# A change to a kernel

A Trainium2 kernel in raw Bass. Each change is traced through the code before it is run; then its result is given, and at the end why.

## The inputs

From the reference program:

~~~python
kernel_name = 'mk_decoder_preln_d2_seqx_r8_e7a213'
~~~

The reference program's inputs, by name, type and shape:

~~~text
x: float32 [2, 512, 128]
ctx_1024: float32 [2, 77, 128]
mask_BxSxS2_bk1: bool [2, 512, 77]
mask_Bx1x1xS2_if1: int32 [2, 1, 1, 77]
L0_attn_W_in: float32 [384, 128]
L0_attn_W_out: float32 [128, 128]
L0_attn_W_g1: float32 [128, 128]
L0_attn_W_g2: float32 [128, 128]
L0_attn_ln_w: float32 [128]
L0_xattn_Wq: float32 [128, 128]
L0_xattn_bq: float32 [128]
L0_xattn_Wk: float32 [128, 128]
L0_xattn_bk: float32 [128]
L0_xattn_Wv: float32 [128, 128]
L0_xattn_bv: float32 [128]
L0_xattn_Wo: float32 [128, 128]
L0_xattn_bo: float32 [128]
L0_ffn_Wr: float32 [128, 8]
L0_ffn_br: float32 [8]
L0_ffn_W1: float32 [8, 128, 256]
L0_ffn_W3: float32 [8, 128, 256]
L0_ffn_W2: float32 [8, 256, 128]
L1_attn_Wq: float32 [128, 128]
L1_attn_bq: float32 [128]
L1_attn_Wk: float32 [128, 128]
L1_attn_bk: float32 [128]
L1_attn_Wv: float32 [128, 128]
L1_attn_bv: float32 [128]
L1_xattn_Wq: float32 [128, 128]
L1_xattn_bq: float32 [128]
L1_xattn_Wk: float32 [128, 128]
L1_xattn_bk: float32 [128]
L1_xattn_Wv: float32 [128, 128]
L1_xattn_bv: float32 [128]
L1_xattn_Wo: float32 [128, 128]
L1_xattn_bo: float32 [128]
L1_ffn_Wr: float32 [128, 8]
L1_ffn_W1: float32 [8, 128, 512]
L1_ffn_b1: float32 [8, 512]
L1_ffn_W2: float32 [8, 512, 128]
L1_ffn_b2: float32 [8, 128]
~~~

## The kernel

This version passes the check below. Parts that the changes do not touch are left out, as marked.

~~~python
from collections import namedtuple
from contextlib import ExitStack
import numpy as np
import concourse.bass as bass
from concourse import mybir
ALU = mybir.AluOpType
ACT = mybir.ActivationFunctionType
AX = mybir.AxisListType
F32 = mybir.dt.float32
BF16 = mybir.dt.bfloat16
U32 = mybir.dt.uint32
I32 = mybir.dt.int32
U8 = mybir.dt.uint8
B, S, D = 2, 512, 128
P = 128
TPB = S // P
NT = B * TPB
KEYS, H, HD = 77, 16, 8
HK = H * KEYS
NCH = -(-HK // P)
LASTR = HK - (NCH - 1) * P
NHC = 3
E0, I0 = 8, 256
C0 = I0 // P
E1, I1 = 8, 512
C1 = I1 // P
CAP = int(S / E1 * 1.25)
LEVELS = 8
EPS = 1e-5
BIG = 1024.0
HEADS_OF_BANK = (6, 6, 4)
HEAD_BASE = (0, 6, 12)
HLO = [min(P * c // KEYS, H - NHC) for c in range(NCH)]
XSCALE = float(HD) ** -0.5
ASCALE = float(D) ** -0.5
LN_X, LN_GLA, LN_X0, LN_F0, LN_ATT, LN_X1, LN_F1 = range(7)
LN_AT = {kb: n for n, kb in enumerate([
    (LN_X, 0), (LN_X, 1), (LN_GLA, 0), (LN_GLA, 1), (LN_X0, 0), (LN_X0, 1), (LN_F0, 0), (LN_F0, 1),
    (LN_ATT, 0), (LN_X1, 0), (LN_ATT, 1), (LN_X1, 1), (LN_F1, 0), (LN_F1, 1)])}
LN_BEFORE = [[LN_AT[LN_X0, 1] + 1 + (i > 6) for i in range(NT + 2)],
             [LN_AT[LN_ATT, 1] + 1 + (i > 3) + (i > 6) for i in range(NT + 2)]]
UNITS = [(b, e) for b in range(B) for e in range(E0)]
LEVEL_BANK = ((5, 6), (7, 4))
VREP_BANK = (3, 1)
A_TILES = ((0,), (1, 3), (2,))
A_COLS = (S, S, 2 * P)
A_PLACE = {0: (0, 0), 1: (1, 0), 3: (1, 3 * P), 2: (2, 0)}
def columns(*parts):
    at, out = 0, {}
    for name, n in parts:
        out[name] = (at, n)
        at += n
    return out, at
EARLY, EARLY_N = columns(("win", 3 * D), ("wg1", D), ("wg2", D), ("wout", D), ("lnw", 1), ("ident", P))
GLA_MASK_N = LEVELS * P
WORK, WORK_N = columns(
# ... lines 57 to 64 left out
HALF, HALF_N = columns(("ident", P), ("below", P), ("ones", P), ("future", P), ("maskout", HK))
def program(nc, x, early, glamask, work, half, padmask, keymask, keyrows, ffn0, ffn1, out):
    ctx = ExitStack()
    with ctx:
        def sb(name, shape, dt=F32):
            return ctx.enter_context(nc.sbuf_tensor(name, shape, dt))
        X = sb("X", [P, NT, D])
        N = sb("N", [P, NT, D])
        nT = sb("nT", [P, NT * P])
# ... lines 74 to 82 left out
        def wk(name, lo=0, n=None):
            at, size = WORK[name]
            return work_sb[:, at + lo:at + (size if n is None else lo + n)]
        def ea(name, lo=0, n=None):
            at, size = EARLY[name]
            return early_sb[:, at + lo:at + (size if n is None else lo + n)]
        def hf(name, rows=P):
            at, size = HALF[name]
            return half_sb[0:rows, at:at + size].bitcast(BF16)
# ... lines 92 to 118 left out
        heads = sb("heads", [P, H, HD])
        headsT = sb("headsT", [P, P])
# ... lines 121 to 124 left out
        two = sb("two", [P, 3, NT])
        sel = sb("sel", [P, 2, NT, E0])
        coef = sb("coef", [P, NT, E0])
# ... lines 128 to 145 left out
        bank = [ctx.enter_context(nc.psum_tensor(f"bank{i}", [P, 512], F32)) for i in range(8)]
# ... lines 147 to 159 left out
        s = namedtuple("Signals", names)(*[ctx.enter_context(nc.semaphore(n)) for n in names])
# ... lines 161 to 163 left out
        ident = ea("ident")
        def total(level, b):
            if level == 0:
                return seq(decay, b)
            at = sum(NT * P >> i for i in range(1, level))
            n = S >> level
            return totals[:, at + b * n:at + (b + 1) * n]
# ... lines 171 to 216 left out
            def add_bias(l, b):
                pool.wait_ge(s.normed, LN_AT[LN_X1 if l else LN_X0, b] + 1)
                xs = X[:, b * TPB:(b + 1) * TPB, :]
                bo = wk("bo1" if l else "bo0").rearrange("p (one d) -> p one d", one=1).broadcast_to([P, TPB, D])
                pool.tensor_tensor(xs, xs, bo, ALU.add).then_inc(s.x_bias, 1)
            def attention(b):
                pool.wait_ge(s.a_max, b + 1)
                pool.partition_all_reduce(gmax[:, b:b + 1], amax[:, b, 3:4], P, bass.bass_isa.ReduceOp.max).then_inc(s.a_gmax, 1)
                pool.wait_ge(s.a_sum, b + 1)
                pool.partition_all_reduce(gsum[:, b:b + 1], asum[:, b, 3:4], P, bass.bass_isa.ReduceOp.add).then_inc(s.a_gsum, 1)
# ... lines 227 to 241 left out
        def _(act):
            def ln_rstd(k, b):
                i = LN_AT[k, b]
                act.wait_ge(s.moments, i + 1)
                if i:
                    act.wait_ge(s.normed, i)
                act.activation(logvar[:, :], moments[:, :, 1], ACT.Ln, bias=tiny[:, 0:1]).then_inc(s.logvar, 1)
                act.wait_ge(s.logvar, i + 1)
                act.activation(rstd[:, :], logvar[:, :], ACT.Exp, scale=-0.5).then_inc(s.rstd, 1)
            def ln_out(k, b, scale=1.0):
                act.wait_ge(s.turned, LN_AT[k, b] + 1)
                act.activation(seq(nT, b), bank[7][:, :], ACT.Copy, scale=scale).then_inc(s.nT, 1)
            act.wait_ge(s.setup, 1)
            act.preload_act_table_set("natural_log_exp_and_others")
# ... lines 256 to 279 left out
            for b in range(B):
                ln_rstd(LN_GLA, b)
                ln_out(LN_GLA, b, scale=ea("lnw"))
            def query(l, b):
                act.wait_ge(s.q_mm, 2 * l + b + 1)
                act.activation(seq(qT, b), bank[5][:, :], ACT.Identity, bias=wk(f"bq{l}")).then_inc(s.qT_ready, 1)
            def attention(b, part):
                if part == 0:
                    act.wait_ge(s.a_qk, 2 * b + 1)
                    act.activation(seq(aqT, b), bank[5][:, :], ACT.Identity, bias=wk("abq")).then_inc(s.a_q, 1)
                elif part == 1:
                    act.wait_ge(s.a_qk, 2 * b + 2)
                    act.activation(seq(akT, b), bank[5][:, :], ACT.Identity, bias=wk("abk")).then_inc(s.a_k, 1)
                elif part < 5:
                    k = part - 2
                    act.wait_ge(s.a_score, 3 * b + k + 1)
                    act.copy(expo[:, b, k, 0:A_COLS[k]], bank[5][:, 0:A_COLS[k]]).then_inc(s.a_raw, 1)
                else:
                    act.wait_ge(s.a_gmax, b + 1)
                    act.mul(nmax[:, b:b + 1], gmax[:, b:b + 1], -ASCALE).then_inc(s.a_nmax, 1)
                    act.wait_ge(s.a_nmax, b + 1)
                    for k, n in enumerate(A_COLS):
                        act.activation(expo[:, b, k, 0:n], expo[:, b, k, 0:n], ACT.Exp, bias=nmax[:, b:b + 1],
                                       scale=ASCALE, accum_out=asum[:, b, k:k + 1]).then_inc(s.a_exp, 1)
            def router_exp(b):
                cf = coef[:, b * TPB:(b + 1) * TPB, :]
                act.wait_ge(s.b_shift, b + 1)
                act.activation(cf, cf, ACT.Exp).then_inc(s.b_exp, 1)
            def cross(l):
                for i in range(NT + 2):
                    if i >= 2:
                        g = l * NT + i - 2
                        act.wait_ge(s.hT, g + 1)
                        act.activation(headsT[:, :], bank[7][:, 0:P], ACT.Identity, bias=wk(f"bv{l}")).then_inc(s.hT_ready, 1)
                    if 1 <= i <= NT:
                        g = l * NT + i - 1
                        if g:
                            act.wait_ge(s.pv, g)
                        for k in range(3):
                            act.wait_ge(s.pT, 3 * g + k + 1)
                            pt = bank[3 + (3 * g + k) % 2]
                            if k < 2:
                                act.copy(ptT[:, 4 * k:4 * k + 4, :].rearrange("p c q -> p (c q)"), pt[:, :]).then_inc(s.pT_ready, 1)
                            else:
                                act.copy(ptT[:, 8, :], pt[:, 0:P])
                                act.copy(ptT[0:LASTR, 9, :], pt[0:LASTR, P:2 * P]).then_inc(s.pT_ready, 1)
                    if i < NT:
                        g = l * NT + i
                        act.wait_ge(s.probs_ready, 3 * g + 3)
                        act.activation(probs[:, g % 2, :], probs[:, g % 2, :], ACT.Exp, scale=XSCALE).then_inc(s.exp_ready, 1)
                    if l == 0:
                        if i == 1:
                            ln_rstd(LN_X0, 1)
                            ln_out(LN_X0, 1)
                            query(0, 1)
                        if i == 6:
                            ln_rstd(LN_F0, 0)
                            ln_out(LN_F0, 0)
                    else:
                        if i == 0:
                            attention(1, 0)
                            attention(1, 1)
                        if i == 1:
                            for part in range(2, 5):
                                attention(1, part)
                        if i == 2:
                            attention(1, 5)
                        if i == 3:
                            ln_rstd(LN_X1, 1)
                            ln_out(LN_X1, 1)
                            query(1, 1)
                        if i == 6:
                            ln_rstd(LN_F1, 0)
                            ln_out(LN_F1, 0)
                        if i == 8:
                            router_exp(0)
            ln_rstd(LN_X0, 0)
            ln_out(LN_X0, 0)
            query(0, 0)
            cross(0)
            act.wait_ge(s.diff, 1)
            act.activation(two[:, 1, 0:TPB], two[:, 0, 0:TPB], ACT.Exp).then_inc(s.ediff, 1)
            ln_rstd(LN_F0, 1)
            ln_out(LN_F0, 1)
            act.wait_ge(s.diff, 2)
            act.activation(two[:, 1, TPB:NT], two[:, 0, TPB:NT], ACT.Exp).then_inc(s.ediff, 1)
            for i in range(len(UNITS)):
                for u in range(C0 * i, C0 * i + C0):
                    act.wait_ge(s.gu, u + 1)
                    if u >= 2:
                        act.wait_ge(s.hid, u - 1)
                    act.activation(gact[:, u % 2, :], bank[2 * (u % 2)][:, :], ACT.Silu).then_inc(s.act, 1)
                if i == E0 + 1:
                    act.preload_act_table_set("natural_log_exp_and_others")
                    ln_rstd(LN_ATT, 0)
                    ln_out(LN_ATT, 0)
                if i == E0 + 2:
                    attention(0, 0)
                    attention(0, 1)
                if i == E0 + 3:
                    for part in range(2, 5):
                        attention(0, part)
                if i == E0 + 4:
                    attention(0, 5)
                if i == E0 + 6:
                    act.preload_act_table_set("natural_log_exp_and_others")
                    ln_rstd(LN_X1, 0)
                    ln_out(LN_X1, 0)
                if i == E0 + 7:
                    query(1, 0)
            act.preload_act_table_set("natural_log_exp_and_others")
            ln_rstd(LN_ATT, 1)
            ln_out(LN_ATT, 1)
            cross(1)
            ln_rstd(LN_F1, 1)
            ln_out(LN_F1, 1)
            def dispatched(b):
                for hf_ in range(2):
                    act.wait_ge(s.xd, 2 * b + hf_ + 1)
                    act.copy(xd[:, 4 * hf_:4 * hf_ + 4, b, :],
                             bank[hf_][:, 0:4 * CAP].rearrange("p (e c) -> p e c", e=4)).then_inc(s.xd_ready, 1)
            def weights_turned(b):
                for e in range(E1):
                    act.wait_ge(s.dpT, b * E1 + e + 1)
                    act.copy(dpT[:, b, e, :], bank[2 + e % 2][0:CAP, :]).then_inc(s.dpT_ready, 1)
# ... lines 405 to 410 left out
        def _(dve):
            def ln_moments(k, b, src):
                i = LN_AT[k, b]
                if i:
                    dve.wait_ge(s.normed, i)
                for j in range(TPB):
                    last = dve.bn_stats(stats[:, j, :], src[:, b * TPB + j, :])
                last.then_inc(s.stats, 1)
                dve.wait_ge(s.stats, i + 1)
                for j in range(TPB):
                    last = dve.bn_aggr(moments[:, j, :], stats[:, j, :])
                last.then_inc(s.moments, 1)
            def ln_norm(k, b, src):
                i = LN_AT[k, b]
                dve.wait_ge(s.rstd, i + 1)
                if i:
                    dve.wait_ge(s.turned, i)
                for j in range(TPB):
                    last = dve.tensor_scalar(N[:, b * TPB + j, :], src[:, b * TPB + j, :], moments[:, j, 0:1],
                                             rstd[:, j:j + 1], ALU.subtract, ALU.mult)
                last.then_inc(s.normed, 1)
            def ln(k, b, src):
                ln_moments(k, b, src)
                ln_norm(k, b, src)
# ... lines 435 to 524 left out
            def router(k, b):
                n = B * k + b
                tb = slice(b * TPB, (b + 1) * TPB)
                dve.wait_ge(s.r_mm, n + 1)
                lg = bank[5][:, 0:TPB * E0].rearrange("p (j e) -> p j e", j=TPB)
                if k == 0:
                    dve.tensor_tensor(logits[:, tb, :], lg, wk("br0").rearrange("p (one e) -> p one e", one=1).broadcast_to([P, TPB, E0]),
                                      ALU.add).then_inc(s.logit, 1)
                else:
                    dve.tensor_copy(logits[:, tb, :], lg).then_inc(s.logit, 1)
                dve.wait_ge(s.logit, n + 1)
                for j in range(TPB):
                    last = dve.max(top[:, b * TPB + j, :], logits[:, b * TPB + j, :])
                last.then_inc(s.top, 1)
                dve.wait_ge(s.top, n + 1)
                if k == 0:
                    dve.tensor_tensor(two[:, 0, tb], top[:, tb, 1], top[:, tb, 0], ALU.subtract).then_inc(s.diff, 1)
                else:
                    dve.tensor_tensor(coef[:, tb, :], logits[:, tb, :], top[:, tb, 0:1].broadcast_to([P, TPB, E1]),
                                      ALU.subtract).then_inc(s.b_shift, 1)
                for j in range(TPB):
                    last = dve.max_index(topi[:, b * TPB + j, :], top[:, b * TPB + j, :], logits[:, b * TPB + j, :])
                last.then_inc(s.topi, 1)
                dve.wait_ge(s.topi, n + 1)
                dve.tensor_copy(topf[:, tb, :], topi[:, tb, 0:2]).then_inc(s.topf, 1)
                dve.wait_ge(s.topf, n + 1)
                ex = wk("experts").rearrange("p (one e) -> p one e", one=1).broadcast_to([P, TPB, E0])
                for r in range(2):
                    last = dve.tensor_tensor(sel[:, r, tb, :], ex, topf[:, tb, r:r + 1].broadcast_to([P, TPB, E0]), ALU.is_equal)
                last.then_inc(s.eq1, 1)
                dve.wait_ge(s.eq1, n + 1)
            def softmax_two(b):
                tb = slice(b * TPB, (b + 1) * TPB)
                dve.wait_ge(s.ediff, b + 1)
                dve.tensor_scalar(two[:, 2, tb], two[:, 1, tb], 1.0, None, ALU.add).then_inc(s.one, 1)
                dve.wait_ge(s.one, b + 1)
                dve.reciprocal(two[:, 0, tb], two[:, 2, tb]).then_inc(s.w1, 1)
                dve.wait_ge(s.w1, b + 1)
                dve.tensor_tensor(two[:, 2, tb], two[:, 0, tb], two[:, 1, tb], ALU.mult).then_inc(s.w2, 1)
                dve.wait_ge(s.w2, b + 1)
                for r, w in ((0, 0), (1, 2)):
                    last = dve.tensor_tensor(sel[:, r, tb, :], sel[:, r, tb, :],
                                             two[:, w, tb].rearrange("p (j one) -> p j one", one=1).broadcast_to([P, TPB, E0]), ALU.mult)
                last.then_inc(s.coef_p, 1)
                dve.wait_ge(s.coef_p, b + 1)
                dve.tensor_tensor(coef[:, tb, :], sel[:, 0, tb, :], sel[:, 1, tb, :], ALU.add).then_inc(s.coef, 1)
            def chosen(b):
                tb = slice(b * TPB, (b + 1) * TPB)
                dve.tensor_tensor(selh[:, tb, :], sel[:, 0, tb, :], sel[:, 1, tb, :], ALU.add).then_inc(s.selh, 1)
# ... lines 574 to 594 left out
            def attention(b, part):
                if part == 0:
                    dve.wait_ge(s.a_v, b + 1)
                    dve.tensor_tensor(av_sb[:, b * TPB:(b + 1) * TPB, :], bank[5][:, :].rearrange("p (j d) -> p j d", j=TPB),
                                      wk("abv").rearrange("p (one d) -> p one d", one=1).broadcast_to([P, TPB, D]),
                                      ALU.add).then_inc(s.av_ready, 1)
                elif part == 1:
                    for k, n in enumerate(A_COLS):
                        dve.wait_ge(s.a_raw, 3 * b + k + 1)
                        dve.tensor_reduce(amax[:, b, k:k + 1], expo[:, b, k, 0:n], AX.X, ALU.max).then_inc(s.a_pmax, 1)
                    dve.wait_ge(s.a_pmax, 3 * b + 3)
                    dve.tensor_reduce(amax[:, b, 3:4], amax[:, b, 0:3], AX.X, ALU.max).then_inc(s.a_max, 1)
                elif part == 2:
                    dve.wait_ge(s.a_exp, 3 * b + 3)
                    dve.tensor_reduce(asum[:, b, 3:4], asum[:, b, 0:3], AX.X, ALU.add).then_inc(s.a_sum, 1)
                else:
                    dve.wait_ge(s.a_gsum, b + 1)
                    dve.reciprocal(rtot[:, b:b + 1], gsum[:, b:b + 1]).then_inc(s.a_rtot, 1)
                    dve.wait_ge(s.a_rtot, b + 1)
                    dve.wait_ge(s.a_pv, b + 1)
                    xs = X[:, b * TPB:(b + 1) * TPB, :].rearrange("p j d -> p (j d)")
                    dve.scalar_tensor_tensor(out=xs, in0=bank[5][:, :], scalar=rtot[:, b:b + 1], in1=xs,
                                             op0=ALU.mult, op1=ALU.add).then_inc(s.x_att, 1)
            def cross(l):
                for i in range(NT + 2):
                    if i < NT:
# ... lines 621 to 623 left out
                        for k, (n, h0) in enumerate(zip(HEADS_OF_BANK, HEAD_BASE)):
                            dve.wait_ge(s.score, 3 * g + k + 1)
                            sc = bank[k][:, 0:n * KEYS].rearrange("p (h k) -> p h k", h=n)
                            dve.tensor_reduce(rowmax[:, h0:h0 + n], sc, AX.X, ALU.max).then_inc(s.rmax, 1)
                            dve.wait_ge(s.rmax, 3 * g + k + 1)
                            dve.tensor_tensor(
# ... lines 630 to 632 left out
                    if 1 <= i <= NT:
                        g = l * NT + i - 1
                        dve.wait_ge(s.pv, g + 1)
                        pvv = bank[6][:, 0:H * (HD + 1)].rearrange("p (h f) -> p h f", h=H)
                        if g:
                            dve.wait_ge(s.heads_r, g)
                        dve.reciprocal(rsum[:, :], pvv[:, :, HD]).then_inc(s.rsum_r, 1)
                        dve.wait_ge(s.rsum_r, g + 1)
                        if g:
                            dve.wait_ge(s.hT, g)
                        dve.tensor_tensor(heads[:, :, :], pvv[:, :, 0:HD],
                                          rsum[:, :].rearrange("p (h one) -> p h one", one=1).broadcast_to([P, H, HD]),
                                          ALU.mult).then_inc(s.heads_r, 1)
                    if i >= 2:
                        g = l * NT + i - 2
                        dve.wait_ge(s.wo, g + 1)
                        dve.wait_ge(s.x_bias, B * l + (i - 2) // TPB + 1)
                        dve.tensor_tensor(X[:, i - 2, :], X[:, i - 2, :], bank[7][:, P:2 * P], ALU.add).then_inc(s.x_res, 1)
                    if l == 0:
                        if i == 0:
# ... lines 653 to 656 left out
                        if i == 5:
                            dve.wait_ge(s.x_res, TPB)
                            ln_moments(LN_F0, 0, X)
                        if i == 6:
                            ln_norm(LN_F0, 0, X)
                        if i == 7:
                            router(0, 0)
                    else:
                        if i == 0:
                            attention(1, 0)
                        if i == 1:
                            attention(1, 1)
                        if i == 2:
                            attention(1, 2)
                            attention(1, 3)
                            dve.wait_ge(s.x_att, B)
                            ln_moments(LN_X1, 1, X)
                        if i == 3:
                            ln_norm(LN_X1, 1, X)
                        if i == 5:
                            dve.wait_ge(s.x_res, NT + TPB)
                            ln_moments(LN_F1, 0, X)
                        if i == 6:
                            ln_norm(LN_F1, 0, X)
                        if i == 7:
                            router(1, 0)
                            chosen(0)
            cross(0)
            softmax_two(0)
            dve.wait_ge(s.x_res, NT)
            ln(LN_F0, 1, X)
            router(0, 1)
            softmax_two(1)
            dve.wait_ge(s.coef, B)
            for i in range(len(UNITS) + 1):
                if i < len(UNITS):
                    for c in range(C0):
# ... lines 694 to 705 left out
                        last = dve.scalar_tensor_tensor(out=X[:, t, :], in0=bank[4][:, j * P:(j + 1) * P],
                                                        scalar=coef[:, t, e:e + 1], in1=X[:, t, :], op0=ALU.mult, op1=ALU.add)
                    last.then_inc(s.x_ffn, 1)
                if i == E0:
                    dve.wait_ge(s.x_ffn, E0)
                    ln_moments(LN_ATT, 0, X)
                if i == E0 + 1:
                    ln_norm(LN_ATT, 0, X)
                if i == E0 + 2:
                    attention(0, 0)
                if i == E0 + 3:
                    attention(0, 1)
                if i == E0 + 4:
                    attention(0, 2)
                if i == E0 + 5:
                    attention(0, 3)
                    dve.wait_ge(s.x_att, 1)
                    ln_moments(LN_X1, 0, X)
                if i == E0 + 6:
                    ln_norm(LN_X1, 0, X)
            dve.wait_ge(s.x_ffn, len(UNITS))
            ln(LN_ATT, 1, X)
            cross(1)
            dve.wait_ge(s.x_res, 2 * NT)
            ln_moments(LN_F1, 1, X)
            softmax_all(0)
# ... lines 732 to 735 left out
            for e in range(E1 + 1):
# ... lines 737 to 746 left out
                if e >= 1:
                    for b in range(B):
# ... lines 749 to 752 left out
                        dve.tensor_tensor(y1[:, (e - 1) % 2, b, :], bank[4 + b][0:CAP, 0:D],
                                          wk("b2", (e - 1) * D, D)[0:CAP, :], ALU.add).then_inc(s.y_ready, 1)
            for b in range(B):
                dve.wait_ge(s.comb, E1 + b)
# ... lines 757 to 759 left out
        def _(pe):
            def mm(o, l, r, start=True, stop=True, **kw):
                return pe.matmul(o, lhsT=l, rhs=r, start=start, stop=stop, **kw)
            def ln(k, b, residuals=0):
                i = LN_AT[k, b]
                pe.wait_ge(s.normed, i + 1)
                if i:
                    pe.wait_ge(s.nT, i)
                if residuals:
                    pe.wait_ge(s.x_res, residuals)
                for j in range(TPB):
                    last = pe.transpose(bank[7][:, j * P:(j + 1) * P], N[:, b * TPB + j, :], ident)
                last.then_inc(s.turned, 1)
            def turned(k, b):
                pe.wait_ge(s.nT, LN_AT[k, b] + 1)
            pe.wait_ge(s.early_in, 16)
            ln(LN_X, 0)
            for b in range(B):
                turned(LN_X, b)
                if b:
                    pe.wait_ge(s.k_ready, b)
                mm(bank[1][:, :], ea("win", 2 * D, D), seq(nT, b)).then_inc(s.p_lg, 1)
                if b:
                    pe.wait_ge(s.q_ready, b)
                mm(bank[0][:, :], ea("win", D, D), seq(nT, b)).then_inc(s.p_q, 1)
                if b:
                    pe.wait_ge(s.g1_ready, b)
# ... lines 787 to 857 left out
            for b in range(B):
# ... lines 859 to 862 left out
                last.then_inc(s.p_out, 1)
            def query(l, b):
                turned(LN_X1 if l else LN_X0, b)
                mm(bank[5][:, :], wk(f"wq{l}"), seq(nT, b)).then_inc(s.q_mm, 1)
            def router(l, b):
                turned(LN_F1 if l else LN_F0, b)
                for j in range(TPB):
                    last = mm(bank[5][:, j * E0:(j + 1) * E0], tile(nT, b * TPB + j), wk(f"wr{l}"))
                last.then_inc(s.r_mm, 1)
            def attention(b, part):
                if part == 0:
                    turned(LN_ATT, b)
                    mm(bank[5][:, :], wk("aq"), seq(nT, b)).then_inc(s.a_qk, 1)
                elif part == 1:
                    pe.wait_ge(s.a_q, b + 1)
                    mm(bank[5][:, :], wk("ak"), seq(nT, b)).then_inc(s.a_qk, 1)
                elif part == 2:
                    pe.wait_ge(s.a_k, b + 1)
                    for j in range(TPB):
                        last = mm(bank[5][:, j * P:(j + 1) * P], tile(nT, b * TPB + j), wk("av"))
                    last.then_inc(s.a_v, 1)
                elif part < 6:
                    k = part - 3
                    if k == 0:
                        pe.wait_ge(s.av_ready, b + 1)
                    else:
                        pe.wait_ge(s.a_raw, 3 * b + k)
                    for kt in A_TILES[k]:
                        at, n, q0 = A_PLACE[kt][1], S - kt * P, b * S + kt * P
                        o = bank[5][:, at:at + n]
                        mm(o[:, 0:P], tile(akT, b * TPB + kt), aqT[:, q0:q0 + P], stop=False)
                        last = mm(o[:, 0:P], hf("ident"), hf("future"), start=False)
                        if n > P:
                            last = mm(o[:, P:n], tile(akT, b * TPB + kt), aqT[:, q0 + P:q0 + n])
                    last.then_inc(s.a_score, 1)
                else:
                    pe.wait_ge(s.a_exp, 3 * b + 3)
                    for j in range(TPB):
                        for kt in range(j + 1):
                            k, at = A_PLACE[kt]
                            c = at + (j - kt) * P
                            last = mm(bank[5][:, j * P:(j + 1) * P], expo[:, b, k, c:c + P], av_sb[:, b * TPB + kt, :],
                                      start=(kt == 0), stop=(kt == j))
                    last.then_inc(s.a_pv, 1)
            def cross(l):
                for i in range(NT + 2):
# ... lines 909 to 918 left out
                            mm(o, tile(qT, i), kblk[:, l, b, cols], stop=False)
                            mT = tile(maskT0, i) if l == 0 else maskT1[:, b, :]
                            mm(o, mT, hf("maskout", KEYS)[:, cols], start=False).then_inc(s.score, 1)
                    if i >= 2:
                        g = l * NT + i - 2
                        pe.wait_ge(s.heads_r, g + 1)
                        if g:
                            pe.wait_ge(s.x_res, g)
                        pe.wait_ge(s.nT, LN_BEFORE[l][i])
                        pe.transpose(bank[7][:, 0:P], heads[:, :, :].rearrange("p h f -> p (h f)"), ident).then_inc(s.hT, 1)
                    if 1 <= i <= NT:
                        g, b = l * NT + i - 1, (i - 1) // TPB
                        pe.wait_ge(s.exp_ready, g + 1)
                        for k in range(3):
                            n = 3 * g + k
                            if n >= 2:
                                pe.wait_ge(s.pT_ready, n - 1)
                            for c in range(4 * k, min(4 * k + 4, NCH)):
                                rows = P if c < NCH - 1 else LASTR
                                last = pe.transpose(bank[3 + n % 2][0:rows, (c % 4) * P:(c % 4 + 1) * P],
                                                    probs[:, g % 2, c * P:c * P + rows], ident)
                            last.then_inc(s.pT, 1)
                        if g:
                            pe.wait_ge(s.heads_r, g)
                        for c in range(NCH):
                            if c % 4 == 0:
# ... lines 945 to 947 left out
                            last = mm(bank[6][:, lo:lo + NHC * (HD + 1)], ptT[0:rows, c, :],
                                      vblk[0:rows, l, b, c * NHC:(c + 1) * NHC, :].rearrange("p h f -> p (h f)"),
                                      start=(c == 0), stop=(c == NCH - 1), skip_group_check=True)
                        last.then_inc(s.pv, 1)
                    if i >= 2:
                        g = l * NT + i - 2
                        pe.wait_ge(s.hT_ready, g + 1)
                        mm(bank[7][:, P:2 * P], headsT[:, :], wk(f"wo{l}")).then_inc(s.wo, 1)
                    done = l * NT + max(i - 1, 0)
                    if l == 0:
                        if i == 1:
                            ln(LN_X0, 1, done)
                            query(0, 1)
                        if i == 6:
                            ln(LN_F0, 0, done)
                            router(0, 0)
                    else:
                        if i == 0:
                            for part in range(3):
                                attention(1, part)
                        if i == 1:
                            for part in range(3, 6):
                                attention(1, part)
                        if i == 2:
                            attention(1, 6)
                        if i == 3:
                            ln(LN_X1, 1, done)
                            query(1, 1)
                        if i == 6:
                            ln(LN_F1, 0, done)
                            router(1, 0)
                        if i == 8:
                            positions(0)
            def positions(b):
                pe.wait_ge(s.selh, b + 1)
                for j in range(TPB):
                    for i in range(j + 1):
                        last = mm(bank[5][:, j * E1:(j + 1) * E1], hf("below") if i == j else hf("ones"), selh[:, b * TPB + i, :],
                                  start=(i == 0), stop=(i == j))
                last.then_inc(s.pos, 1)
# ... lines 988 to 996 left out
            for i in range(len(UNITS) + 1):
# ... lines 998 to 1003 left out
                        for m in range(2):
                            last = mm(bank[2 * (u % 2) + m][:, :], ffn0_sb[:, e, m, c * P:(c + 1) * P], seq(nT, b))
                        last.then_inc(s.gu, 1)
                if i == 0:
                    ln(LN_F0, 1, NT)
                    pe.wait_ge(s.logit, 1)
                    router(0, 1)
                if i >= 1:
                    b, e = UNITS[i - 1]
                    pe.wait_ge(s.hid, C0 * i)
                    if i >= 2:
                        pe.wait_ge(s.x_ffn, i - 1)
                    for j in range(TPB):
                        for c in range(C0):
                            last = mm(bank[4][:, j * P:(j + 1) * P], hid[:, (i - 1) % 2, c, j * P:(j + 1) * P],
                                      ffn0_sb[:, e, 2, c * P:(c + 1) * P], start=(c == 0), stop=(c == C0 - 1))
                    last.then_inc(s.down, 1)
                if i == E0 + 1:
                    ln(LN_ATT, 0)
                    pe.wait_ge(s.logit, 2)
                if i == E0 + 2:
                    for part in range(3):
                        attention(0, part)
                if i == E0 + 3:
                    for part in range(3, 6):
                        attention(0, part)
                if i == E0 + 4:
                    attention(0, 6)
                if i == E0 + 6:
                    ln(LN_X1, 0)
                if i == E0 + 7:
                    query(1, 0)
            ln(LN_ATT, 1)
            cross(1)
            ln(LN_F1, 1, 2 * NT)
            def dispatch(b):
                pe.wait_ge(s.disp, (b + 1) * TPB)
                for half_ in range(2):
                    if b:
                        pe.wait_ge(s.xd_ready, half_ + 1)
                    for j in range(TPB):
                        t = b * TPB + j
                        last = mm(bank[half_][:, 0:4 * CAP], N[:, t, :],
                                  disp[:, t, 4 * half_:4 * half_ + 4, :].rearrange("p e c -> p (e c)"), start=(j == 0), stop=(j == TPB - 1))
                    last.then_inc(s.xd, 1)
            def turn_weights(b):
                pe.wait_ge(s.wdisp, (b + 1) * TPB)
                for e in range(E1):
                    n = b * E1 + e
                    if n >= 2:
                        pe.wait_ge(s.dpT_ready, n - 1)
                    for j in range(TPB):
                        last = pe.transpose(bank[2 + e % 2][0:CAP, j * P:(j + 1) * P], wdisp[:, b * TPB + j, e, :], ident)
                    last.then_inc(s.dpT, 1)
            pe.wait_ge(s.slot, 1)
            router(1, 1)
            dispatch(0)
            pe.wait_ge(s.logit, 4)
            positions(1)
            turn_weights(0)
# ... lines 1064 to 1096 left out
def constants():
# ... lines 1098 to 1102 left out
        key, query = r[:, None] // seg, r[None, :] // seg
# ... lines 1104 to 1111 left out
    def put(name, a):
        at, n = HALF[name]
        half[:a.shape[0], at:at + n] = a
# ... lines 1115 to 1118 left out
    put("maskout", np.tile(-1e18 * np.eye(KEYS), (1, H)))
    return levels.reshape(P, -1), head, rows.reshape(P, -1), both, (half.view(np.uint32) >> 16).astype(np.uint16)
def kernel(**a):
# ... lines 1122 to 1127 left out
    def pack(index, total, values):
        out = np.zeros((P, total), np.float32)
        for name, (at, n) in index.items():
            out[:, at:at + n] = values[name]
        return out
# ... lines 1133 to 1135 left out
    ctxT = [np.tile(a["ctx_1024"][b].T, (1, 3)) for b in range(B)]
# ... lines 1137 to 1160 left out
    args = [nc.dram_tensor(f"in_{n}", v.shape, mybir.dt.from_np(v.dtype), kind="ExternalInput").ap() for n, v in arrays.items()]
    out = nc.dram_tensor("out", (B, S, D), F32, kind="ExternalOutput").ap()
# ... lines 1163 to 1166 left out
~~~

## The check

Each version is built for the chip and then run in the instruction-level simulator with its race detector on. The run must end, and the outputs must be finite and agree with the reference within bounds. A version can fail by a data race, a semaphore race, a deadlock, NaN or inf, wrong values, a read of memory that it has not written, or a refusal by the build. The simulator fills memory that was never written with NaN and refuses most reads of bytes that still belong to an earlier tile.

## Change 1, to the kernel above

~~~diff
--- before.py
+++ after.py
@@ -307,15 +307,29 @@
                 act.activation(cf, cf, ACT.Exp).then_inc(s.b_exp, 1)
             def cross(l):
                 for i in range(NT + 2):
-                    if i >= 2:
-                        g = l * NT + i - 2
-                        act.wait_ge(s.hT, g + 1)
-                        act.activation(headsT[:, :], bank[7][:, 0:P], ACT.Identity, bias=wk(f"bv{l}")).then_inc(s.hT_ready, 1)
-                    if 1 <= i <= NT:
-                        g = l * NT + i - 1
-                        if g:
-                            act.wait_ge(s.pv, g)
-                        for k in range(3):
+                    if l == 0:
+                        if i == 2:
+                            ln_out(LN_X0, 1)
+                        if i == 3:
+                            query(0, 1)
+                        if i == 7:
+                            ln_out(LN_F0, 0)
+                    else:
+                        if i == 1:
+                            attention(1, 2)
+                        if i == 2:
+                            attention(1, 4)
+                        if i == 7:
+                            ln_out(LN_F1, 0)
+                    for k in range(3):
+                        if k == 2 and i >= 2:
+                            g = l * NT + i - 2
+                            act.wait_ge(s.hT, g + 1)
+                            act.activation(headsT[:, :], bank[7][:, 0:P], ACT.Identity, bias=wk(f"bv{l}")).then_inc(s.hT_ready, 1)
+                        if 1 <= i <= NT:
+                            g = l * NT + i - 1
+                            if g and k == 0:
+                                act.wait_ge(s.pv, g)
                             act.wait_ge(s.pT, 3 * g + k + 1)
                             pt = bank[3 + (3 * g + k) % 2]
                             if k < 2:
@@ -328,29 +342,25 @@
                         act.wait_ge(s.probs_ready, 3 * g + 3)
                         act.activation(probs[:, g % 2, :], probs[:, g % 2, :], ACT.Exp, scale=XSCALE).then_inc(s.exp_ready, 1)
                     if l == 0:
-                        if i == 1:
+                        if i == 0:
                             ln_rstd(LN_X0, 1)
-                            ln_out(LN_X0, 1)
-                            query(0, 1)
-                        if i == 6:
+                        if i == 5:
                             ln_rstd(LN_F0, 0)
-                            ln_out(LN_F0, 0)
-                    else:
+                    if l == 1:
+                        if i == 5:
+                            ln_rstd(LN_F1, 0)
                         if i == 0:
+                            ln_out(LN_ATT, 1)
                             attention(1, 0)
                             attention(1, 1)
                         if i == 1:
-                            for part in range(2, 5):
-                                attention(1, part)
+                            attention(1, 3)
                         if i == 2:
                             attention(1, 5)
                         if i == 3:
                             ln_rstd(LN_X1, 1)
                             ln_out(LN_X1, 1)
                             query(1, 1)
-                        if i == 6:
-                            ln_rstd(LN_F1, 0)
-                            ln_out(LN_F1, 0)
                         if i == 8:
                             router_exp(0)
             ln_rstd(LN_X0, 0)
@@ -360,36 +370,45 @@
             act.wait_ge(s.diff, 1)
             act.activation(two[:, 1, 0:TPB], two[:, 0, 0:TPB], ACT.Exp).then_inc(s.ediff, 1)
             ln_rstd(LN_F0, 1)
-            ln_out(LN_F0, 1)
-            act.wait_ge(s.diff, 2)
-            act.activation(two[:, 1, TPB:NT], two[:, 0, TPB:NT], ACT.Exp).then_inc(s.ediff, 1)
             for i in range(len(UNITS)):
                 for u in range(C0 * i, C0 * i + C0):
                     act.wait_ge(s.gu, u + 1)
                     if u >= 2:
                         act.wait_ge(s.hid, u - 1)
                     act.activation(gact[:, u % 2, :], bank[2 * (u % 2)][:, :], ACT.Silu).then_inc(s.act, 1)
-                if i == E0 + 1:
+                    if (i, u % C0) == (E0 + 2, 0):
+                        attention(0, 0)
+                    if (i, u % C0) == (E0 + 2, 1):
+                        attention(0, 1)
+                    if (i, u % C0) == (E0 + 3, 0):
+                        attention(0, 2)
+                    if (i, u % C0) == (E0 + 3, 1):
+                        attention(0, 3)
+                    if (i, u % C0) == (E0 + 4, 0):
+                        attention(0, 4)
+                    if (i, u % C0) == (E0 + 6, 1):
+                        ln_out(LN_X1, 0)
+                    if (i, u % C0) == (E0 + 7, 1):
+                        query(1, 0)
+                if i == 1:
+                    ln_out(LN_F0, 1)
+                if i == 2:
+                    act.preload_act_table_set("natural_log_exp_and_others")
+                    act.wait_ge(s.diff, 2)
+                    act.activation(two[:, 1, TPB:NT], two[:, 0, TPB:NT], ACT.Exp).then_inc(s.ediff, 1)
+                if i == E0:
                     act.preload_act_table_set("natural_log_exp_and_others")
                     ln_rstd(LN_ATT, 0)
+                if i == E0 + 1:
                     ln_out(LN_ATT, 0)
-                if i == E0 + 2:
-                    attention(0, 0)
-                    attention(0, 1)
-                if i == E0 + 3:
-                    for part in range(2, 5):
-                        attention(0, part)
                 if i == E0 + 4:
+                    act.preload_act_table_set("natural_log_exp_and_others")
                     attention(0, 5)
-                if i == E0 + 6:
+                if i == E0 + 5:
                     act.preload_act_table_set("natural_log_exp_and_others")
                     ln_rstd(LN_X1, 0)
-                    ln_out(LN_X1, 0)
-                if i == E0 + 7:
-                    query(1, 0)
             act.preload_act_table_set("natural_log_exp_and_others")
             ln_rstd(LN_ATT, 1)
-            ln_out(LN_ATT, 1)
             cross(1)
             ln_rstd(LN_F1, 1)
             ln_out(LN_F1, 1)
@@ -659,35 +678,31 @@
                             ln_moments(LN_F0, 0, X)
                         if i == 6:
                             ln_norm(LN_F0, 0, X)
-                        if i == 7:
+                        if i == 8:
                             router(0, 0)
                     else:
                         if i == 0:
                             attention(1, 0)
-                        if i == 1:
+                        if i == 2:
                             attention(1, 1)
-                        if i == 2:
+                        if i == 3:
                             attention(1, 2)
                             attention(1, 3)
                             dve.wait_ge(s.x_att, B)
-                            ln_moments(LN_X1, 1, X)
-                        if i == 3:
-                            ln_norm(LN_X1, 1, X)
+                            ln(LN_X1, 1, X)
                         if i == 5:
                             dve.wait_ge(s.x_res, NT + TPB)
                             ln_moments(LN_F1, 0, X)
                         if i == 6:
                             ln_norm(LN_F1, 0, X)
-                        if i == 7:
+                        if i == 8:
                             router(1, 0)
                             chosen(0)
             cross(0)
             softmax_two(0)
             dve.wait_ge(s.x_res, NT)
             ln(LN_F0, 1, X)
-            router(0, 1)
-            softmax_two(1)
-            dve.wait_ge(s.coef, B)
+            dve.wait_ge(s.coef, 1)
             for i in range(len(UNITS) + 1):
                 if i < len(UNITS):
                     for c in range(C0):
@@ -706,22 +721,25 @@
                         last = dve.scalar_tensor_tensor(out=X[:, t, :], in0=bank[4][:, j * P:(j + 1) * P],
                                                         scalar=coef[:, t, e:e + 1], in1=X[:, t, :], op0=ALU.mult, op1=ALU.add)
                     last.then_inc(s.x_ffn, 1)
+                if i == 2:
+                    router(0, 1)
+                if i == 3:
+                    softmax_two(1)
+                    dve.wait_ge(s.coef, B)
                 if i == E0:
                     dve.wait_ge(s.x_ffn, E0)
                     ln_moments(LN_ATT, 0, X)
-                if i == E0 + 1:
                     ln_norm(LN_ATT, 0, X)
                 if i == E0 + 2:
                     attention(0, 0)
-                if i == E0 + 3:
+                if i == E0 + 4:
                     attention(0, 1)
-                if i == E0 + 4:
+                if i == E0 + 5:
                     attention(0, 2)
-                if i == E0 + 5:
                     attention(0, 3)
                     dve.wait_ge(s.x_att, 1)
                     ln_moments(LN_X1, 0, X)
-                if i == E0 + 6:
+                if i == E0 + 5:
                     ln_norm(LN_X1, 0, X)
             dve.wait_ge(s.x_ffn, len(UNITS))
             ln(LN_ATT, 1, X)
@@ -919,17 +937,43 @@
                             mm(o, tile(qT, i), kblk[:, l, b, cols], stop=False)
                             mT = tile(maskT0, i) if l == 0 else maskT1[:, b, :]
                             mm(o, mT, hf("maskout", KEYS)[:, cols], start=False).then_inc(s.score, 1)
-                    if i >= 2:
-                        g = l * NT + i - 2
-                        pe.wait_ge(s.heads_r, g + 1)
-                        if g:
-                            pe.wait_ge(s.x_res, g)
-                        pe.wait_ge(s.nT, LN_BEFORE[l][i])
-                        pe.transpose(bank[7][:, 0:P], heads[:, :, :].rearrange("p h f -> p (h f)"), ident).then_inc(s.hT, 1)
-                    if 1 <= i <= NT:
-                        g, b = l * NT + i - 1, (i - 1) // TPB
-                        pe.wait_ge(s.exp_ready, g + 1)
-                        for k in range(3):
+                    done = l * NT + max(i - 2, 0)
+                    if l == 0:
+                        if i == 2:
+                            ln(LN_X0, 1, done)
+                        if i == 3:
+                            query(0, 1)
+                        if i == 7:
+                            ln(LN_F0, 0, done)
+                        if i == 8:
+                            router(0, 0)
+                    else:
+                        if i == 0:
+                            ln(LN_ATT, 1)
+                            for part in range(3):
+                                attention(1, part)
+                        if i == 1:
+                            attention(1, 3)
+                        if i == 2:
+                            attention(1, 5)
+                        if i == 3:
+                            attention(1, 6)
+                        if i == 7:
+                            ln(LN_F1, 0, done)
+                        if i == 8:
+                            router(1, 0)
+                    for k in range(3):
+                        if k == 2 and i >= 2:
+                            g = l * NT + i - 2
+                            pe.wait_ge(s.heads_r, g + 1)
+                            if g:
+                                pe.wait_ge(s.x_res, g)
+                            pe.wait_ge(s.nT, LN_BEFORE[l][i])
+                            pe.transpose(bank[7][:, 0:P], heads[:, :, :].rearrange("p h f -> p (h f)"), ident).then_inc(s.hT, 1)
+                        if 1 <= i <= NT:
+                            g, b = l * NT + i - 1, (i - 1) // TPB
+                            if k == 0:
+                                pe.wait_ge(s.exp_ready, g + 1)
                             n = 3 * g + k
                             if n >= 2:
                                 pe.wait_ge(s.pT_ready, n - 1)
@@ -938,6 +982,8 @@
                                 last = pe.transpose(bank[3 + n % 2][0:rows, (c % 4) * P:(c % 4 + 1) * P],
                                                     probs[:, g % 2, c * P:c * P + rows], ident)
                             last.then_inc(s.pT, 1)
+                    if 1 <= i <= NT:
+                        g, b = l * NT + i - 1, (i - 1) // TPB
                         if g:
                             pe.wait_ge(s.heads_r, g)
                         for c in range(NCH):
@@ -953,29 +999,12 @@
                         g = l * NT + i - 2
                         pe.wait_ge(s.hT_ready, g + 1)
                         mm(bank[7][:, P:2 * P], headsT[:, :], wk(f"wo{l}")).then_inc(s.wo, 1)
-                    done = l * NT + max(i - 1, 0)
-                    if l == 0:
+                    if l == 1:
                         if i == 1:
-                            ln(LN_X0, 1, done)
-                            query(0, 1)
-                        if i == 6:
-                            ln(LN_F0, 0, done)
-                            router(0, 0)
-                    else:
-                        if i == 0:
-                            for part in range(3):
-                                attention(1, part)
-                        if i == 1:
-                            for part in range(3, 6):
-                                attention(1, part)
-                        if i == 2:
-                            attention(1, 6)
+                            attention(1, 4)
                         if i == 3:
-                            ln(LN_X1, 1, done)
+                            ln(LN_X1, 1, l * NT + i - 1)
                             query(1, 1)
-                        if i == 6:
-                            ln(LN_F1, 0, done)
-                            router(1, 0)
                         if i == 8:
                             positions(0)
             def positions(b):
@@ -1004,10 +1033,30 @@
                         for m in range(2):
                             last = mm(bank[2 * (u % 2) + m][:, :], ffn0_sb[:, e, m, c * P:(c + 1) * P], seq(nT, b))
                         last.then_inc(s.gu, 1)
-                if i == 0:
-                    ln(LN_F0, 1, NT)
-                    pe.wait_ge(s.logit, 1)
-                    router(0, 1)
+                        if (i, c) == (1, 1):
+                            ln(LN_F0, 1, NT)
+                        if (i, c) == (2, 1):
+                            pe.wait_ge(s.logit, 1)
+                            router(0, 1)
+                        if (i, c) == (E0 + 1, 1):
+                            ln(LN_ATT, 0)
+                            pe.wait_ge(s.logit, 2)
+                        if (i, c) == (E0 + 2, 0):
+                            attention(0, 0)
+                        if (i, c) == (E0 + 2, 1):
+                            attention(0, 1)
+                        if (i, c) == (E0 + 3, 0):
+                            attention(0, 3)
+                        if (i, c) == (E0 + 3, 1):
+                            attention(0, 4)
+                        if (i, c) == (E0 + 4, 0):
+                            attention(0, 5)
+                        if (i, c) == (E0 + 5, 1):
+                            attention(0, 6)
+                        if (i, c) == (E0 + 6, 1):
+                            ln(LN_X1, 0)
+                        if (i, c) == (E0 + 7, 1):
+                            query(1, 0)
                 if i >= 1:
                     b, e = UNITS[i - 1]
                     pe.wait_ge(s.hid, C0 * i)
@@ -1018,22 +1067,8 @@
                             last = mm(bank[4][:, j * P:(j + 1) * P], hid[:, (i - 1) % 2, c, j * P:(j + 1) * P],
                                       ffn0_sb[:, e, 2, c * P:(c + 1) * P], start=(c == 0), stop=(c == C0 - 1))
                     last.then_inc(s.down, 1)
-                if i == E0 + 1:
-                    ln(LN_ATT, 0)
-                    pe.wait_ge(s.logit, 2)
                 if i == E0 + 2:
-                    for part in range(3):
-                        attention(0, part)
-                if i == E0 + 3:
-                    for part in range(3, 6):
-                        attention(0, part)
-                if i == E0 + 4:
-                    attention(0, 6)
-                if i == E0 + 6:
-                    ln(LN_X1, 0)
-                if i == E0 + 7:
-                    query(1, 0)
-            ln(LN_ATT, 1)
+                    attention(0, 2)
             cross(1)
             ln(LN_F1, 1, 2 * NT)
             def dispatch(b):
~~~

### Trace

1. Hunks, in the diff's order.
 - ACT `cross`: `ln_out`, `query` and attention pieces move to the start of a trip. The `headsT` evacuation (bank 7) moves to k==2 of the `ptT` loop. `ln_rstd` for (X0,1), (F0,0) and (F1,0) moves earlier, and `ln_out(LN_ATT, 1)` moves into trip 0.
 - ACT FFN loop: `ln_out(LN_F0, 1)`, the second `ediff` Exp, attention(0,*), LN_X1 and query(1,0) are spread over units.
 - DVE: routers go to i==8, attention(1, 1) to attention(1, 3) are later, `router(0, 1)` and `softmax_two(1)` go to units 2 and 3, and ATT/X1 norms move earlier.
 - PE `cross`: banks 5 and 7 work moves to trip start; the heads transpose moves to k==2.
 - PE FFN: LN, router and attention move inside the c loop; `ln(LN_ATT, 1)` moves into cross(1).

2. LN numbering is X0: 4,5; F0: 6,7; ATT0 8; X1_0 9; ATT1 10; X1_1 11; F1: 12,13. Every engine must meet them in that order. PE new order: X0_1 at cross(0) i=2, F0_0 at i=7, F0_1 at unit (1,1), ATT0 at (9,1), X1_0 at (14,1), ATT1 at cross(1) i=0, X1_1 at the end of i=3, F1_0 at i=7, F1_1 after. ACT `ln_out` and `ln_rstd` follow the same order, and so does DVE as printed.

3. Bank 7 in cross: does `ln` overwrite an unread residual? At trip start `done = l * NT + max(i - 2, 0)`. Trip i-1 issued `wo` for local tile i-3, so i-2 residuals exist; at l=0, i=7 the wait is x_res>=5, exactly all of them. The late `ln(LN_X1, 1, l * NT + i - 1)` at i=3 waits x_res>=10, after tile 1 of that layer. Both cover bank 7.

4. Can the heads transpose overwrite bank 7 before `ln_out` read it? `LN_BEFORE[0]` is 6, then 7 for i>6. X0_1 (nT=6) is at the start of i=2, and F0_0 (nT=7) at the start of i=7, both before k==2 of that trip. `LN_BEFORE[1]` is 11, 12 for i>3, 13 for i>6: ATT1 at i=0, X1_1 at the end of i=3, F1_0 at the start of i=7. All agree, and no wait names a value that only a later trip makes.

5. The k loop, l=0, i=2. PE: k=0 waits exp_ready 2, then pT 4; k=1, pT 5; k=2 waits heads_r 1 and nT 6, increments hT, waits pT_ready 4, then pT 6. ACT: `ln_out` waits turned 6, copies k=0 and k=1, then hT 1 and `headsT`, then k=2. The two orders match. `g` is reassigned in each k, so i-2 does not leak into `3 * g + k`. At i=9 only the heads pass runs. PE reassigns `g, b` before the value matmuls, so `vblk` gets the right b.

 `headsT` reuse: hT follows PE's x_res>=g, which follows the previous `wo`.

6. cross(0) LN cycle. ACT at the end of i=0 waits moments 6. DVE's matching lines under `if i == 0:` are left out (653 to 656); whether they normalise there or at i==1 is unseen. Only moments before DVE's i=1 work is required, and the printed guard is i==0. PE's query(0,1) at i=3 comes before the i=4 scores that read its `qT`; the score waits themselves are partly left out.

 F0_0: DVE moments end i=5 after x_res 4; ACT `ln_rstd` end i=5; DVE norm end i=6; PE start i=7; ACT `ln_out` start i=7; PE router i=8; DVE router end i=8. Each producer precedes its consumer.

7. FFN start. DVE waits coef 1 only, and units 0 to 7 read `coef` of b=0. ACT unit 1 end waits turned 8, given by PE (1,1), whose normed 8 came before the loop. PE (2,1) waits logit 1 and nT 8, then r_mm 2. DVE i=2 first needs unit 1's down (emitted after (2,1), needing hid 4 and x_ffn 1), then the router gives diff 2. ACT's unit-2 tail then gives ediff 2. DVE i=3 does `softmax_two(1)` before b=1 coefficients are read at units 8 on. Is there a cycle? ACT has already delivered act 6 before waiting on diff 2, so DVE reaches the router.

8. Units 8 to 15.
 - ATT0: DVE i=8 has hid 18 and x_ffn 8, moments 9; ACT tail of 8 gives rstd; DVE norm; PE (9,1); ACT tail of 9 gives nT 9.
 - PE (10,0) a_qk 1, ACT a_q; PE (10,1) a_qk 2, ACT a_k; PE tail of 10 `attention(0, 2)`; DVE i=10 av_ready.
 - PE (11,0), (11,1), (12,0) scores against ACT copies at the same slots: a_raw 1, 2, 3. DVE i=12 takes the max; ACT tail of 12 does the Exp; PE (13,1) a_pv; DVE i=13 x_att and moments 10; ACT tail of 13 rstd; DVE norm in the second `if i == E0 + 5`.
 - PE (14,1) ln, ACT (14,1); PE (15,1) query, ACT (15,1).
 Bank 5 is always waited: logit 2, a_q, a_k, av_ready, a_raw, a_exp; the query follows normed 10, which follows x_att.

9. nT overwrites. ATT0 replaces `seq(nT, 0)` after unit 7's matmuls; `turned` comes from a PE transpose issued later, and the Trainium skill says matmuls start and complete in program order. X1_0 replaces it after `attention(0, 2)`. ATT1 replaces `seq(nT, 1)` after unit 15. Each is ordered by `turned`.

10. The removed `ln(LN_ATT, 1)` before cross(1) held PE until normed 11. Do cross(1) scores now hit banks 0 to 2 while ACT or DVE still reads them? PE at i=16 passes `pe.wait_ge(s.hid, C0 * i)`, 32. The hid producer is in left-out lines, but `act` follows the gate read, and hid already guards reuse of `gact`, and the up product is its natural source. Bank 4 is rewritten first by pT n=25 in i=1, behind exp_ready 9, hence probs_ready, which DVE makes after its x_ffn work. Ordered as well.

11. cross(1). i=0: scores, `ln(LN_ATT, 1)`, parts 0 to 2; ACT does its Exp, then `ln_out` and both projections; DVE av_ready 2. PE start i=1 a_score 4, ACT start i=1; PE end i=1 a_score 5, ACT end i=1; PE start i=2 a_score 6, ACT start i=2. DVE end i=2 a_max; ACT end i=2 a_exp 6; PE start i=3 a_pv; DVE end i=3 x_att, then a whole `ln`, whose rstd 12 comes from ACT end i=3 after moments 12. PE end i=3 waits x_res 10 and normed 12, both earlier on DVE. No loop closes. At i=8 PE router gives r_mm 3, DVE gives b_shift and selh, ACT `router_exp(0)` and PE `positions(0)` follow.

12. Shared LN buffers. `rstd` and `logvar` are rewritten only after `act.wait_ge(s.normed, i)`, moments after DVE's same wait, and N after turned. Moving `ln_rstd` earlier keeps those waits. No operand, shape or allocation is new. Silu and Exp alternate as before with preloads ahead of the moved Ln/Exp calls.

13. Weighing: no cycle, lost wait or reordered count appears. The riskiest new access is cross(1)'s first scores into banks 0 to 2 without the old normed 11 wait, closed by `pe.wait_ge(s.hid, C0 * i)` at i=16. Residual doubt lies in left-out waits of `cross`. The forecast is a pass.

Verdict before the run: it passes the check (chance of passing: 85 in 100).

### Result

The version passed the check.

## Why change 1 passed

A near version deadlocked:

~~~text
DeadlockException: Deadlock detected!
simulate(): machine quiescent with 14 timeline(s) still parked — deadlock:
  Core 0: DVE waits for PE, PE waits for DVE.
  Core 0: DVE is stuck at I-1411 (EventSemaphore, just before kernel.py:720): down (Sem185) is 13 and must be >= 14. PE I-2795 (Matmult, kernel.py:779) would add 1, but comes 13 instructions after I-2781, where PE is stuck; 2 more instructions would add to it.
  Core 0: PE is stuck at I-2781 (EventSemaphore, just before kernel.py:788): normed (Sem114) is 9 and must be >= 10. DVE I-1421 (TensorScalarPtr, kernel.py:447) would add 1, but comes 9 instructions after I-1411, where DVE is stuck; 4 more instructions would add to it.
[cut]
~~~

From that version to this one:

~~~diff
--- before.py
+++ after.py
@@ -320,5 +320,4 @@
                         if i == 2:
                             attention(1, 4)
-                            attention(1, 5)
                         if i == 7:
                             ln_out(LN_F1, 0)
@@ -357,4 +356,6 @@
                         if i == 1:
                             attention(1, 3)
+                        if i == 2:
+                            attention(1, 5)
                         if i == 3:
                             ln_rstd(LN_X1, 1)
@@ -685,6 +686,6 @@
                         if i == 2:
                             attention(1, 1)
+                        if i == 3:
                             attention(1, 2)
-                        if i == 3:
                             attention(1, 3)
                             dve.wait_ge(s.x_att, B)
@@ -739,5 +740,5 @@
                     dve.wait_ge(s.x_att, 1)
                     ln_moments(LN_X1, 0, X)
-                if i == E0 + 6:
+                if i == E0 + 5:
                     ln_norm(LN_X1, 0, X)
             dve.wait_ge(s.x_ffn, len(UNITS))
~~~

The place where the near version broke is unit 14, where PE runs `ln(LN_X1, 0)` at `(i, c) == (E0 + 6, 1)`. That transpose waits `normed` >= 10 and sits before the same trip's down matmuls, whose `last.then_inc(s.down, 1)` gives the 14th `down`.

In the near version DVE called `ln_norm(LN_X1, 0, X)` under `if i == E0 + 6:`. That lies after trip 14's accumulation, which needs `down` >= 14. The message shows both ends: DVE at I-1411 has `down` 13, and PE at I-2781 has `normed` 9. PE's I-2795 and DVE's I-1421 would each free the other, and each lies behind the wait where its own engine is stuck.

The passing version norms under `if i == E0 + 5:`, after only `down` 13, which PE issues in trip 13's tail. ACT's `ln_rstd(LN_X1, 0)` stands at the tail of its unit 13, so `rstd` 10 needs nothing from trip 14.

In the original kernel PE's `ln(LN_X1, 0)` followed `last.then_inc(s.down, 1)` in trip 14, so the later norm was safe there. The rule comes from the code and the message: an in-order queue must not wait for a value whose producer waits for something later on that queue.

On a chip. No chip run of this version is shown, and a pass in the simulator leaves that open.

The trace in hindsight. The forecast was right. Step 8 covers the place where the near version broke: it puts the norm "in the second `if i == E0 + 5`" and PE's transpose at (14,1), which is the order that the near version lacked. It did not spell out that DVE's trip 14 needs `down` 14, issued after that transpose. Step 13 ranked another place as riskiest. 

Step 6 rested on left-out lines for DVE's `LN_X0` work. Step 10 guessed that the up product is the "natural source" of `hid`. The pass settles both doubts for the simulator only.

To carry over. When a block that waits on another engine is moved ahead of a per-trip increment such as `down`, check that the other engine makes the awaited value before its own wait for that increment.
